# A change to a kernel

A Trainium2 kernel in raw Bass. Each change is traced through the code before it is run; then its result is given, and at the end why.

## The inputs

From the reference program:

~~~python
kernel_name = 'mk_decoder_postln_d2_seqx_r8_577a51'
~~~

The reference program's inputs, by name, type and shape:

~~~text
x: float32 [8, 256, 128]
ctx_1024: float32 [8, 512, 128]
L0_attn_ln_att_g: float32 [128]
L0_attn_ln_att_b: float32 [128]
L0_attn_ln_ffn_g: float32 [128]
L0_attn_ln_ffn_b: float32 [128]
L0_attn_att_time_decay: float32 [128]
L0_attn_att_time_first: float32 [128]
L0_attn_att_mix_k: float32 [128]
L0_attn_att_mix_v: float32 [128]
L0_attn_att_mix_r: float32 [128]
L0_attn_att_wk: float32 [128, 128]
L0_attn_att_wv: float32 [128, 128]
L0_attn_att_wr: float32 [128, 128]
L0_attn_att_wo: float32 [128, 128]
L0_attn_ffn_mix_k: float32 [128]
L0_attn_ffn_mix_r: float32 [128]
L0_attn_ffn_wk: float32 [128, 512]
L0_attn_ffn_wv: float32 [512, 128]
L0_attn_ffn_wr: float32 [128, 128]
L0_xattn_q_w: float32 [128, 128]
L0_xattn_k_w: float32 [128, 128]
L0_xattn_norm_w: float32 [128]
L0_xattn_gate_w: float32 [128, 128]
L0_xattn_gate_b: float32 [128]
L0_ffn_Wr: float32 [8, 128]
L0_ffn_W1: float32 [8, 128, 512]
L0_ffn_b1: float32 [8, 512]
L0_ffn_Wo: float32 [512, 128]
L0_ffn_bo: float32 [128]
L0_ffn_gamma: float32 [128]
L0_ffn_beta: float32 [128]
L1_attn_W_attn: float32 [128, 384]
L1_attn_b_attn: float32 [384]
L1_attn_W_proj: float32 [128, 128]
L1_attn_b_proj: float32 [128]
L1_xattn_Wq: float32 [1024, 128]
L1_xattn_bq: float32 [1024]
L1_xattn_Wk: float32 [1024, 128]
L1_xattn_bk: float32 [1024]
L1_xattn_Wv: float32 [1024, 128]
L1_xattn_bv: float32 [1024]
L1_xattn_Wo: float32 [128, 1024]
L1_ffn_Wr: float32 [128, 8]
L1_ffn_br: float32 [8]
L1_ffn_W1: float32 [8, 128, 512]
L1_ffn_b1: float32 [8, 512]
L1_ffn_W2: float32 [8, 512, 128]
L1_ffn_b2: float32 [8, 128]
~~~

## The kernel

This version passes the check below. Parts that the changes do not touch are left out, as marked.

~~~python
from contextlib import ExitStack
import concourse.bass as bass
from concourse import mybir
F32 = mybir.dt.float32
BF16 = mybir.dt.bfloat16
U32 = mybir.dt.uint32
ALU = mybir.AluOpType
ACT = mybir.ActivationFunctionType
AX = mybir.AxisListType
P = 128
D = 128
BATCH, SEQ, CTX = 8, 256, 512
GROUP = 2
ITERS = BATCH // GROUP
TOK = GROUP * SEQ
TT = TOK // P
QT = SEQ // P
# ... lines 18 to 20 left out
HT = LIN // P
E = 8
# ... lines 23 to 25 left out
XH, DK = 16, 64
PAIRS = XH // 2
CAP = max(1, int(SEQ / E * 1.25))
# ... lines 29 to 31 left out
R_LNG, R_LNB, R_FLNG, R_FLNB, R_DECAY, R_FIRST, R_MK, R_MV, R_MR, R_FMK, R_FMR, R_NORMW = range(12)
R_BATT = 12
R_BQ = 14
R_BK = R_BQ + PAIRS
# ... lines 36 to 52 left out
):
    with ExitStack() as stack:
        def sb(name, shape, dt=F32):
            return stack.enter_context(nc.sbuf_tensor(name, shape, dt))
        def semaphore(name):
            return stack.enter_context(nc.semaphore(name))
        wk, wv, wr, wo = (sb(n, [P, D]) for n in ("wk", "wv", "wr", "wo"))
# ... lines 60 to 88 left out
        before = sb("before", [P, P], BF16)
# ... lines 90 to 122 left out
        X0 = sb("X0", [P, TT, D])
# ... lines 124 to 126 left out
        NHAT = sb("NHAT", [P, TT, D])
# ... lines 128 to 134 left out
        hT = sb("hT", [P, GROUP, SEQ + 1])
        o_max, p_num, q_den = (sb(n, [P, GROUP, SEQ + 1]) for n in ("o_max", "p_num", "q_den"))
        w_bc = sb("w_bc", [P, SEQ])
# ... lines 138 to 146 left out
        prob = att_c(2, CTX + SEQ)
        probT = att_c(2, CTX + SEQ)
# ... lines 149 to 160 left out
        V = sb("V", [P, TT, D])
# ... lines 162 to 174 left out
        OT = sb("OT", [P, TOK])
# ... lines 176 to 199 left out
        zk, zv, zr = by_seq(qT[:, :]), by_seq(kT[:, :]), by_seq(qpT[:, :])
        dT, kS, vS = by_seq(OT[:, :]), by_seq(nT[:, :]), by_seq(flat(V))
# ... lines 202 to 204 left out
        ps = stack.enter_context(nc.psum_tensor("ps", [P, 8, 512], F32))
        def bank(i):
            return ps[:, i, :]
        def tiles(i):
            return ps[:, i, :].rearrange("p (t d) -> p t d", t=TT)
        def seqs(i):
            return ps[:, i, :].rearrange("p (b s) -> p b s", b=GROUP)
# ... lines 212 to 218 left out
        RNS, LNS = 3, 6
        rvar_ready, rrstd_ready = semaphore("rvar_ready"), semaphore("rrstd_ready")
        var_ready, rstd_ready = semaphore("var_ready"), semaphore("rstd_ready")
        p_ready, tnum_ready = semaphore("p_ready"), semaphore("tnum_ready")
        xhat_ready, hT_ps, hT_ready = semaphore("xhat_ready"), semaphore("hT_ps"), semaphore("hT_ready")
        mix_ready, kvr_ps, kvr_ready = semaphore("mix_ready"), semaphore("kvr_ps"), semaphore("kvr_ready")
# ... lines 225 to 246 left out
        xg_ready, g_ready, gT_ps, gT_ready, og_ps = (
            semaphore(n) for n in ("xg_ready", "g_ready", "gT_ps", "gT_ready", "og_ps"))
# ... lines 249 to 253 left out
        q_ready, k_ready = semaphore("q_ready"), semaphore("k_ready")
# ... lines 255 to 281 left out
        for row, v in ((R_LNG, ln_att_g), (R_LNB, ln_att_b), (R_FLNG, ln_ffn_g), (R_FLNB, ln_ffn_b),
                       (R_DECAY, time_decay), (R_FIRST, time_first), (R_MK, mix_k), (R_MV, mix_v),
                       (R_MR, mix_r), (R_FMK, ffn_mix_k), (R_FMR, ffn_mix_r), (R_NORMW, norm_w)):
            rec_loads.append((col_rows[row:row + 1, :], one_row(v)))
        rec_loads += [
# ... lines 287 to 292 left out
            (wk[:, :], att_wk), (wv[:, :], att_wv), (wr[:, :], att_wr), (wo[:, :], att_wo),
            (fwk[:, :], ffn_wk), (fwv[:, :, :], half(ffn_wv, D)), (fwr[:, :], ffn_wr),
        ]
        for i, v in enumerate((gate_b, a1_b[2 * D:3 * D], m0_bo, a1_bp, m0_gamma, m0_beta, norm_w)):
# ... lines 297 to 300 left out
        def col(i):
            return cols[:, i:i + 1]
# ... lines 303 to 305 left out
                weight_turns.append(([xw_raw[:, w, g + i, :] for i in range(4)], xwT[:, w, g:g + 4, :]))
        weight_turns.append(([gw_raw[:, :]], gwT[:, :]))
# ... lines 308 to 314 stand in the diff
        def at(view, it):
            if isinstance(it, int):
# ... lines 317 to 320 left out
        def _(sp):
            def load_x(it):
                sp.dma_start(X0[:, :, :], at(x_v, it)).then_inc(x_loaded, 16)
# ... lines 324 to 329 left out
            for dst, src in rec_loads:
                sp.dma_start(dst, src).then_inc(rec_loaded, 16)
            for dst, src in loads:
                sp.dma_start(dst, src).then_inc(weights_loaded, 16)
# ... lines 334 to 343 left out
        def _(pe):
            def turn(src, b):
                for t in range(TT):
                    last = pe.transpose(ps[:, b, t * P:(t + 1) * P], src[:, t, :], ident[:, :])
                return last
            def turn_x(it, n, layers):
                pe.wait_ge(layer_done, it * LAYERS + layers)
                turn(X, 0).then_inc(xT_ps, 1)
# ... lines 352 to 359 left out
            def set_up(n):
                if n >= SETUP_BANKS:
                    pe.wait_ge(wT_sb, n - SETUP_BANKS + 1)
                b, i = n % SETUP_BANKS, n - N_TURNS
                if n < N_TURNS:
                    for g, src in enumerate(weight_turns[n][0]):
# ... lines 366 to 376 left out
            def turn_ctx(n):
                pe.wait_ge(ctx_loaded, n * 16 + 16)
                for g in range(2):
# ... lines 380 to 392 stand in the diff
            def rec_feed(n):
                pe.wait_ge(mix_ready, n * 5 + 4)
                for h, b in enumerate((6, 7, 5, 6)):
                    if h == 3:
                        pe.wait_ge(kf_relu, n * HT + 1)
                    pe.matmul(bank(b), fwk[:, h * P:(h + 1) * P], zk[:, :, :], start=True, stop=True)\
                        .then_inc(kf_ps, 1)
                pe.wait_ge(mix_ready, n * 5 + 5)
                pe.wait_ge(kf_relu, n * HT + 2)
                token_major(7, zr[:, :, :].rearrange("p b s -> p (b s)"), fwr[:, :]).then_inc(rf_ps, 1)
                pe.wait_ge(kf_ready, n * HT + HT)
                for t in range(TT):
                    for h in range(HT):
                        last = pe.matmul(ps[:, 5, t * D:(t + 1) * D], big2[:, h, t * P:(t + 1) * P],
# ... lines 407 to 421 stand in the diff
                pe.wait_ge(nhat_ready, it + 1)
                turn(NHAT, 1).then_inc(nT_ps, 1)
                pe.wait_ge(nT_ready, it + 1)
                pe.matmul(bank(3), qk_fold[:, :], nT[:, :], start=True, stop=True).then_inc(qp_ps, 1)
                pe.wait_ge(ctxT_ready, it * 2 + 2)
                pe.wait_ge(qp_ready, it + 1)
                def logits(t):
# ... lines 429 to 431 left out
                    pe.matmul(bank(base), q, ctxT[:, b * CTX:(b + 1) * CTX], start=True, stop=True)
                    k0 = b * SEQ + nk - P
                    if tq:
                        pe.matmul(ps[:, base + 1, 0:nk - P], q, nT[:, b * SEQ:k0], start=True, stop=True)
# ... lines 436 to 464 left out
            def mixture_top1(it):
# ... lines 466 to 474 left out
                def pick_rows(e):
                    pe.matmul(bank(3 + e % 2), pick[:, e, :], ohT_bf[:, :], start=True, stop=True)\
# ... lines 477 to 482 left out
                for e in range(E):
                    pe.wait_ge(xe_ready, it * E + e + 1)
                    for h in range(HT):
                        last = pe.matmul(bank(acc[h]), w1a[:, e, h * P:(h + 1) * P], XE[:, e % 2, :],
# ... lines 487 to 489 left out
                    if 1 <= e <= HT:
                        pe.matmul(bank(acc[e - 1]), b1a[:, (e - 1) * P:e * P], ohT[:, :], start=False, stop=False)
# ... lines 492 to 499 left out
            def project_q(it, j, b):
                pe.wait_ge(staged, it * PAIRS + j + 1)
                pe.matmul(bank(b), wq_s[:, :], XT[:, :], start=True, stop=True).then_inc(q_ps, 1)
            def project_k(b, seq):
                pe.matmul(bank(b), wk_s[:, :], ctxT[:, seq * CTX:(seq + 1) * CTX], start=True, stop=True)\
# ... lines 505 to 511 left out
            def sparse_attention(it):
                turn_x(it, 3, 3)
                pe.matmul(bank(1), wattn[:, 0:D], XT[:, :], start=True, stop=True).then_inc(qkv_ps, 1)
                pe.matmul(bank(2), wattn[:, D:2 * D], XT[:, :], start=True, stop=True).then_inc(qkv_ps, 1)
# ... lines 516 to 522 left out
                def scores(hh, u):
                    pe.wait_ge(qm_ready, it * NH + 2 * hh + u + 1)
                    for b in range(GROUP):
                        o = 2 * u + b
                        for tq in range(QT):
                            c = tq * KW
                            k0 = b * SEQ + tq * (SEQ - KW)
                            pe.matmul(ps[:, o, c:c + KW], ident_bf[:, :], sparse[:, c:c + KW], start=True, stop=False)
                            last = pe.matmul(ps[:, o, c:c + KW], qm[:, u, b * SEQ + tq * P:b * SEQ + (tq + 1) * P],
# ... lines 532 to 572 left out
                turn(O, 0).then_inc(oT_ps, 1)
                pe.wait_ge(oT_ready, it + 1)
                token_major(1, OT, wproj[:, :], row_of(V_BPROJ)).then_inc(proj_ps, 1)
                pe.wait_ge(staged, it * PAIRS + 1)
                project_k(6, 0)
# ... lines 578 to 584 stand in the diff
                    if s == 0:
                        pe.wait_ge(q_ready, it * PAIRS + j + 1)
# ... lines 587 to 590 left out
                    pe.matmul(bank(s % 2), QTs[r, u, t * P:(t + 1) * P],
# ... lines 592 to 609 left out
                def turn_context(j):
                    pe.wait_ge(o_ready, it * PAIRS + j + 1)
                    turn(Cx, 6).then_inc(ctT_ps, 1)
                def project_out(j, b):
                    pe.wait_ge(ctT_ready, it * PAIRS + j + 1)
                    for t in range(TT):
                        last = pe.matmul(ps[:, b, t * D:(t + 1) * D], CTs[:, t * P:(t + 1) * P],
                                         xwT[:, 3, bass.ds(j, 1), :], start=True, stop=True)
                    last.then_inc(wo_ps, 1)
                def between_steps(j, s, first, more):
# ... lines 620 to 627 left out
                    if s == 3 and not first:
                        project_out(j - 1, 6)
# ... lines 630 to 638 left out
                def pair(j, u, first=False, more=True):
                    for s in range(NS):
# ... lines 641 to 643 left out
                        if s + 2 < NS:
                            scores(j, u, s + 2)
# ... lines 646 to 651 stand in the diff
                scores(0, 0, 1)
                pair(0, 0, first=True)
                with pe.Fori(0, PAIRS // 2 - 1) as jj:
# ... lines 655 to 662 stand in the diff
                    o = ps[:, 1, t * E:(t + 1) * E]
# ... lines 664 to 671 stand in the diff
                    if t % QT:
                        pe.matmul(o, ones_bf[:, :], A_bf[:, t - 1, :], start=True, stop=False)
# ... lines 674 to 683 left out
                for t in range(TT):
                    for k in range(SB):
# ... lines 686 to 693 stand in the diff
                def up(e):
                    for h in range(HT):
# ... lines 696 to 706 left out
                up(0)
                for e in range(E):
# ... lines 709 to 716 stand in the diff
                        n = min(P, SLOTS - k * P)
                        last = pe.transpose(ps[0:n, b, k * D:(k + 1) * D], yT[:, b, k * P:k * P + n], ident[:, :])
# ... lines 719 to 724 left out
                        last = pe.matmul(ps[:, 4, t * D:(t + 1) * D], combT[0:n, k, t * P:(t + 1) * P],
                                         ySl[0:n, t // QT, k, :], start=(k == 0), stop=(k == SB - 1))
# ... lines 727 to 739 stand in the diff
                group(it)
            group(ITERS - 1, more=False)
        @block.scalar
        def _(act):
            def copy(dst, src):
                return act.activation(dst, src, ACT.Copy)
            def set_up(n):
                act.wait_ge(wT_ps, n + 1)
                b = n % SETUP_BANKS
                if n >= N_TURNS:
                    dst, src = (qk_fold, gamma_bc, beta_bc, normw_bc, bo_bc)[n - N_TURNS][:, :], ps[:, b, 0:D]
                else:
                    srcs, dst = weight_turns[n]
                    src = tiles(b) if len(srcs) == 4 else ps[:, b, 0:srcs[0].shape[0]]
                copy(dst, src).then_inc(wT_sb, 1)
            set_up(0)
            act.wait_ge(wT_sb, 1)
            act.activation(decay_e[:, :], col(R_DECAY), ACT.Exp).then_inc(cols_ready, 1)
            act.wait_ge(cols_ready, 5)
            def x_turned(it, n):
                act.wait_ge(xT_ps, it * 5 + n)
                copy(XT[:, :], bank(0)).then_inc(xT_ready, 1)
            def ctx_turned(n):
# ... lines 763 to 776 stand in the diff
            def rec_receptance(n):
                act.wait_ge(kvr_ps, n * 3 + 3)
                act.activation(rS[:, :, :], seqs(5), ACT.Sigmoid).then_inc(kvr_ready, 1)
            def rec_rectify(n):
                for h, b in enumerate((6, 7, 5, 6)):
                    act.wait_ge(kf_ps, n * HT + h + 1)
                    act.activation(big[:, h, :], bank(b), ACT.Relu).then_inc(kf_relu, 1)
# ... lines 784 to 798 stand in the diff
                for t in range(TT):
                    if t:
                        act.drain()
                    last = act.activation(junk[:, :], X[:, t, :], ACT.Square, scale=float(D) ** -0.5,
# ... lines 803 to 806 left out
                act.activation(nT[:, :], bank(1), ACT.Identity, scale=col(R_NORMW)).then_inc(nT_ready, 1)
                act.wait_ge(qp_ps, it + 1)
                act.activation(qpT[:, :], bank(3), ACT.Copy, scale=float(D) ** -0.5).then_inc(qp_ready, 1)
                def exps(t):
# ... lines 811 to 813 left out
                    act.activation(prob[:, t % 2, 0:n], psf[:, lo:lo + n], ACT.Exp, bias=nmax[:, t:t + 1],
# ... lines 815 to 817 left out
                for t in range(TT):
                    n = CTX + (t % QT + 1) * P
                    act.wait_ge(pT_ps, it * TT + t + 1)
                    copy(probT[:, 0, 0:n], psf[:, 4 * 512:4 * 512 + n]).then_inc(pT_ready, 1)
# ... lines 822 to 825 left out
            def mixture_top1(it):
                x_turned(it, 2)
                act.wait_ge(ohT_ps, it + 1)
                copy(ohT_bf[:, :], ps[0:E, 2, :]).then_inc(ohT_ready, 1)
                copy(ohT[:, :], ps[0:E, 2, :]).then_inc(ohT_ready, 1)
                for h, b in enumerate((5, 6, 7, 0)):
                    act.wait_ge(pre_ps, it * HT + h + 1)
                    act.activation(big[:, h, :], bank(b), ACT.Gelu).then_inc(inter_ready, 1)
            def sparse_attention(it):
                x_turned(it, 3)
                act.wait_ge(qkv_ps, it * 4 + 1)
                act.activation(qT[:, :], bank(1), ACT.Identity, bias=battq_scaled[:, 0:1], scale=float(HD) ** -0.5)\
                    .then_inc(qk_ready, 1)
                act.wait_ge(qkv_ps, it * 4 + 2)
                act.activation(kT[:, :], bank(2), ACT.Identity, bias=col(R_BATT + 1)).then_inc(qk_ready, 1)
                act.wait_ge(qkv_ps, it * 4 + 3)
                copy(V[:, :, :], tiles(3)).then_inc(v_ready, 1)
                def exps(hh, u):
                    act.wait_ge(s_max, it * NH + 2 * hh + u + 1)
                    for t in range(TT):
                        c = (t % QT) * KW
                        last = act.activation(SP_[:, u, t, :], ps[:, 2 * u + t // QT, c:c + KW], ACT.Exp,
                                              bias=snm[:, u, t:t + 1], accum_out=srs[:, u, t:t + 1])
                    last.then_inc(s_exp, 1)
                def turned(hh, u):
                    act.wait_ge(sT_ps, it * NH + 2 * hh + u + 1)
                    copy(spT[:, u, :], bank(4 + u)).then_inc(sT_ready, 1)
# ... lines 853 to 860 left out
                turned(NH // 2 - 1, 1)
                act.wait_ge(gT_ps, it + 1)
# ... lines 863 to 869 stand in the diff
                    act.activation(QTs[:, u, :], bank(b), ACT.Identity, bias=bq_scaled[:, bass.ds(j, 1)],
                                   scale=float(DK) ** -0.5).then_inc(q_ready, 1)
                def keys(j, u, b, seq):
# ... lines 873 to 875 left out
                    act.activation(KTs[:, u, seq * CTX:(seq + 1) * CTX], bank(b), ACT.Identity,
                                   bias=cols[:, bass.ds(R_BK + j, 1)]).then_inc(k_ready, 1)
                def exps(j, u, s):
                    act.wait_ge(c_max, it * (NS * PAIRS) + j * NS + s + 1)
                    act.activation(cprob[:, s % 2, :], bank(s % 2), ACT.Exp, bias=nmax[:, s:s + 1],
                                   accum_out=rsum[:, u, s:s + 1]).then_inc(c_exp, 1)
                def context(j):
                    act.wait_ge(ctT_ps, it * PAIRS + j + 1)
                    act.wait_ge(cols_ready, 5)
                    act.activation(CTs[:, :], bank(6), ACT.Identity, bias=cols[:, bass.ds(R_BV + j, 1)])\
                        .then_inc(ctT_ready, 1)
                def pair(j, u, first=False, more=True):
                    for s in range(NS):
# ... lines 889 to 892 left out
                        if s % 2:
                            act.wait_ge(cT_ps, it * (NS * PAIRS) + j * NS + s + 1)
                            copy(cprobT[:, 1, :], bank(3)).then_inc(cT_odd, 1)
# ... lines 896 to 898 left out
                            context(j - 1)
                        if s == 3 and more:
# ... lines 901 to 906 stand in the diff
                queries(0, 0, 7)
                exps(0, 0, 0)
                pair(0, 0, first=True)
                with act.Fori(0, PAIRS // 2 - 1) as jj:
# ... lines 911 to 923 stand in the diff
                act.wait_ge(combT_ps, it + 1)
                for k in range(SB):
# ... lines 926 to 933 stand in the diff
                    for h in range(HT):
                        last = act.activation(hid[:, e % 2, h, :], ps[:, e % 2, h * W:(h + 1) * W], ACT.Relu,
                                              bias=col(R_B1 + e * HT + h))
                    last.then_inc(hid_ready, 1)
                relu(0)
# ... lines 939 to 952 stand in the diff
                        n = min(P, SLOTS - k * P)
                        last = copy(ySl[0:n, b, k, :], ps[0:n, b, k * D:(k + 1) * D])
# ... lines 955 to 967 stand in the diff
                group(it)
            group(ITERS - 1, more=False)
        @block.gpsimd
        def _(pool):
# ... lines 972 to 998 left out
            for dst, src in ((ident_bf, ident), (causal, causal_f), (before, before_f), (iota_e, iota_ei),
                             (iota_c, iota_ci)):
                pool.tensor_copy(dst[:, :], src[:, :])
# ... lines 1002 to 1004 left out
            def rstd_of(it, n, eps):
                pool.wait_ge(var_ready, it * LNS + n)
                pool.tensor_tensor(vare[:, :], variance, eps[:, :], ALU.add)
                pool.drain()
                pool.tensor_tensor(rstd[:, :], vare[:, :], neg_half[:, :], ALU.pow).then_inc(rstd_ready, 1)
            def rec_rstd(n, k):
                pool.wait_ge(rvar_ready, n * RNS + k)
                pool.tensor_tensor(vare[:, :], variance, eps_ln[:, :], ALU.add)
                pool.drain()
                pool.tensor_tensor(rstd[:, :], vare[:, :], neg_half[:, :], ALU.pow).then_inc(rrstd_ready, 1)
            def rec_numerator(n):
                pool.wait_ge(wkv_exp, n * 4 + 2)
                pool.tensor_tensor(b2v[:, :, :], ex[1][:, :, :], vS[:, :, :], ALU.mult).then_inc(b2v_ready, 1)
                pool.wait_ge(wkv_exp, n * 4 + 4)
                pool.tensor_tensor(bv_[:, :, :], ex[3][:, :, :], vS[:, :, :], ALU.mult)
                pool.wait_ge(p_ready, n + 1)
                pool.tensor_tensor(t_num[:, :, :], ex[2][:, :, :], p_num[:, :, 0:SEQ], ALU.mult)
                pool.drain()
                pool.tensor_tensor(t_num[:, :, :], t_num[:, :, :], bv_[:, :, :], ALU.add)
                pool.drain()
                pool.wait_ge(kvr_ready, n * 3 + 3)
                pool.tensor_tensor(t_num[:, :, :], t_num[:, :, :], rS[:, :, :], ALU.mult).then_inc(tnum_ready, 1)
# ... lines 1027 to 1031 left out
            def group(it, more=True):
                pool.wait_ge(ssq_ready, it + 1)
                pool.tensor_tensor(vare[:, :], ssq[:, :], eps_rms[:, :], ALU.add)
# ... lines 1035 to 1037 left out
                for t in range(TT):
                    last = pool.tensor_tensor(nTok[:, t, :], NHAT[:, t, :], normw_bc[:, :], ALU.mult)
# ... lines 1040 to 1043 left out
                stage(it, 0)
                rstd_of(it, 4, eps_ln)
                with pool.Fori(0, PAIRS - 1) as j:
# ... lines 1047 to 1055 stand in the diff
                if more:
                    rec_rstd(it + 1, 3)
            rec_rstd(0, 1)
            rec_numerator(0)
            rec_rstd(0, 2)
            pool.wait_ge(wT_sb, N_SETUP)
            rec_rstd(0, 3)
# ... lines 1063 to 1066 left out
        def _(dve):
            def moments(src):
                for t in range(TT):
                    dve.bn_stats(bn[:, t, :], src[:, t, :])
                dve.drain()
                for t in range(TT):
                    last = dve.bn_aggr(mv[:, t, :], bn[:, t, :])
                return last
            def normalised(src, dst):
                for t in range(TT):
                    last = dve.tensor_scalar(dst[:, t, :], src[:, t, :], mv[:, t, 0:1], rstd[:, t:t + 1],
                                             ALU.subtract, ALU.mult)
                return last
            def layer_norm(it, n, src, dst):
                moments(src).then_inc(var_ready, 1)
                dve.wait_ge(rstd_ready, it * LNS + n)
                return normalised(src, dst)
            def rec_norm(n, k, src, dst):
# ... lines 1085 to 1099 stand in the diff
            dve.memset(q_den[:, :, 0:1], 0.0)
            dve.memset(w_bc[:, :], 0.0)
            dve.wait_ge(cols_ready, 1)
            dve.tensor_scalar(decay_w[:, :], decay_e[:, :], -1.0, None, ALU.mult).then_inc(cols_ready, 1)
            dve.tensor_scalar(bq_scaled[:, :], cols[:, R_BQ:R_BQ + PAIRS], float(DK) ** -0.5, None, ALU.mult)\
                .then_inc(cols_ready, 1)
            dve.tensor_scalar(battq_scaled[:, :], col(R_BATT), float(HD) ** -0.5, None, ALU.mult)\
                .then_inc(cols_ready, 1)
# ... lines 1108 to 1119 stand in the diff
                    dve.tensor_tensor_scan(o_max[:, b, 1:SEQ + 1], w_bc[:, :], kS[:, b, :], -1e38, ALU.add, ALU.max)
                dve.drain()
                for b in range(GROUP):
                    last = dve.scalar_tensor_tensor(out=ex[0][:, b, :], in0=o_max[:, b, 0:SEQ], scalar=decay_w[:, 0:1],
                                                    in1=o_max[:, b, 1:SEQ + 1], op0=ALU.add, op1=ALU.subtract)
                last.then_inc(wkv_arg, 1)
                dve.tensor_tensor(ex[1][:, :, :], kS[:, :, :], o_max[:, :, 1:SEQ + 1], ALU.subtract)\
                    .then_inc(wkv_arg, 1)
                for b in range(GROUP):
                    dve.scalar_tensor_tensor(out=o_new[:, b, :], in0=kS[:, b, :], scalar=col(R_FIRST),
                                             in1=o_max[:, b, 0:SEQ], op0=ALU.add, op1=ALU.max)
                dve.drain()
                dve.tensor_tensor(ex[2][:, :, :], o_max[:, :, 0:SEQ], o_new[:, :, :], ALU.subtract)\
                    .then_inc(wkv_arg, 1)
                dve.scalar_tensor_tensor(out=ex[3][:, :, :], in0=kS[:, :, :], scalar=col(R_FIRST), in1=o_new[:, :, :],
                                         op0=ALU.add, op1=ALU.subtract).then_inc(wkv_arg, 1)
            def rec_wkv(n):
                dve.wait_ge(wkv_exp, n * 4 + 2)
                for b in range(GROUP):
                    dve.tensor_tensor_scan(q_den[:, b, 1:SEQ + 1], ex[0][:, b, :], ex[1][:, b, :], 0.0, ALU.mult, ALU.add)
                dve.wait_ge(b2v_ready, n + 1)
                for b in range(GROUP):
                    last = dve.tensor_tensor_scan(p_num[:, b, 1:SEQ + 1], ex[0][:, b, :], b2v[:, b, :], 0.0,
                                                  ALU.mult, ALU.add)
# ... lines 1144 to 1146 left out
                dve.tensor_tensor(t_den[:, :, :], ex[2][:, :, :], q_den[:, :, 0:SEQ], ALU.mult)
                dve.drain()
                dve.tensor_tensor(t_den[:, :, :], t_den[:, :, :], ex[3][:, :, :], ALU.add)
# ... lines 1150 to 1153 left out
                dve.tensor_tensor(rec[:, :, :], rec[:, :, :], t_num[:, :, :], ALU.mult).then_inc(wkv_ready, 1)
            def rec_second_norm(n):
                dve.wait_ge(att_ps, n + 1)
# ... lines 1157 to 1165 stand in the diff
                dve.tensor_tensor(X1[:, :, :], X1[:, :, :], X0[:, :, :], ALU.add)
                dve.wait_ge(rf_ready, n + 1)
                dve.wait_ge(ffn_ps, n + 1)
                dve.tensor_tensor(rf[:, :, :], rf[:, :, :], tiles(5), ALU.mult)
                dve.drain()
                dve.tensor_tensor(rf[:, :, :], rf[:, :, :], X1[:, :, :], ALU.add)
# ... lines 1172 to 1182 stand in the diff
                for t in range(TT):
                    last = dve.tensor_scalar(NHAT[:, t, :], X[:, t, :], rstd[:, t:t + 1], None, ALU.mult)
# ... lines 1185 to 1195 left out
                for t in range(TT):
                    dve.scalar_tensor_tensor(out=Y[:, t, :], in0=ps[:, 6, t * D:(t + 1) * D], scalar=rinv[:, t:t + 1],
                                             in1=X[:, t, :], op0=ALU.mult, op1=ALU.subtract)
                dve.drain()
                dve.wait_ge(alpha_ready, it + 1)
                dve.tensor_tensor(Y[:, :, :], Y[:, :, :], alpha[:, :, :], ALU.mult)
                dve.drain()
                dve.scalar_tensor_tensor(out=Y[:, :, :], in0=X[:, :, :], scalar=2.0, in1=Y[:, :, :],
                                         op0=ALU.mult, op1=ALU.add)
                dve.drain()
                layer_norm(it, 1, Y, X).then_inc(layer_done, 1)
            def mixture_top1(it):
# ... lines 1208 to 1222 left out
                for e in range(E):
                    dve.wait_ge(pick_ps, it * E + e + 1)
                    dve.tensor_tensor(XE[:, e % 2, :], XT[:, :], bank(3 + e % 2), ALU.mult).then_inc(xe_ready, 1)
                for t in range(TT):
                    dve.tensor_tensor(NHAT[:, t, :], X[:, t, :], bo_bc[:, :], ALU.add)
                    dve.tensor_tensor(X1[:, t, :], X[:, t, :], beta_bc[:, :], ALU.add)
                dve.drain()
                dve.wait_ge(moe_ps, it + 1)
                dve.tensor_tensor(Y[:, :, :], NHAT[:, :, :], tiles(1), ALU.add)
                dve.drain()
                moments(Y).then_inc(var_ready, 1)
                dve.drain()
                for t in range(TT):
                    dve.scalar_tensor_tensor(out=Y[:, t, :], in0=Y[:, t, :], scalar=mv[:, t, 0:1], in1=gamma_bc[:, :],
                                             op0=ALU.subtract, op1=ALU.mult)
                dve.drain()
                dve.wait_ge(rstd_ready, it * LNS + 2)
                for t in range(TT):
                    dve.scalar_tensor_tensor(out=Y[:, t, :], in0=Y[:, t, :], scalar=rstd[:, t:t + 1], in1=X1[:, t, :],
                                             op0=ALU.mult, op1=ALU.add)
                dve.drain()
                layer_norm(it, 3, Y, X).then_inc(layer_done, 1)
            def sparse_attention(it):
                def mask_head(hh, u):
                    dve.tensor_scalar(qm[:, u, :], qT[:, :], head_mask[:, bass.ds(2 * hh + u, 1)], None, ALU.mult)\
# ... lines 1248 to 1260 left out
                def normalise(hh, u):
                    dve.wait_ge(so_ps, it * NH + 2 * hh + u + 1)
                    dve.tensor_tensor(O[:, :, bass.ds((2 * hh + u) * HD, HD)],
                                      ps[:, 6 + u, 0:TT * HD].rearrange("p (t d) -> p t d", t=TT),
                                      sri[:, u, :].unsqueeze(2).to_broadcast([P, TT, HD]), ALU.mult)\
# ... lines 1266 to 1280 left out
                for b in range(GROUP):
                    last = dve.tensor_copy(XTg[:, b, :, :], XT[:, b * SEQ + P - CB:b * SEQ + P].unsqueeze(1)
# ... lines 1283 to 1288 left out
                dve.tensor_tensor(Vg[:, :, :].rearrange("p b (h d) -> p b h d", h=NH),
                                  ps[:, 4, 0:GROUP * D].rearrange("p (b h d) -> p b h d", b=GROUP, h=NH),
                                  head_mask[:, :].unsqueeze(2).unsqueeze(1).to_broadcast([P, GROUP, NH, HD]), ALU.mult)
# ... lines 1292 to 1300 left out
                dve.tensor_tensor(Og[:, :, :, :], ps[:, 5, 0:GROUP * D].rearrange("p (b h d) -> p b h d", b=GROUP, h=NH),
                                  sri_all[:, :, :].rearrange("p h (b t) -> p b h t", t=QT)[:, :, :, 1:2]
                                  .to_broadcast([P, GROUP, NH, HD]), ALU.mult)
# ... lines 1304 to 1306 left out
                dve.tensor_tensor(second, second, Og[:, :, :, :].rearrange("p b h d -> p b (h d)"), ALU.add)\
                    .then_inc(so_ready, 1)
                dve.wait_ge(proj_ps, it + 1)
# ... lines 1310 to 1316 stand in the diff
                def row_max(j, s):
                    dve.wait_ge(c_ps, it * (NS * PAIRS) + j * NS + s + 1)
                    dve.tensor_reduce(nmax[:, s:s + 1], bank(s % 2), AX.X, ALU.max, negate=True)\
                        .then_inc(c_max, 1)
                def turned(j, s):
                    dve.wait_ge(cT_ps, it * (NS * PAIRS) + j * NS + s + 1)
                    dve.tensor_copy(cprobT[:, 0, :], bank(2)).then_inc(cT_even, 1)
                def normalise(j, u):
                    dve.wait_ge(o_ps, it * PAIRS + j + 1)
                    for h in range(2):
                        last = dve.tensor_tensor(
                            Cx[:, :, h * DK:(h + 1) * DK], tiles(4 + u)[:, :, h * DK:(h + 1) * DK],
                            rinv[:, h * TT:(h + 1) * TT].unsqueeze(2).to_broadcast([P, TT, DK]), ALU.mult)
                    last.then_inc(o_ready, 1)
                def add_projected(j, b):
                    dve.wait_ge(wo_ps, it * PAIRS + j + 1)
                    dve.tensor_tensor(X1[:, :, :], X1[:, :, :], tiles(b), ALU.add).then_inc(wo_added, 1)
                def pair(j, u, first=False, more=True):
                    for s in range(NS):
# ... lines 1336 to 1339 left out
                        if s == 4 and not first:
                            add_projected(j - 1, 6)
# ... lines 1342 to 1344 left out
                            context_values(j + 1, 1 - u, 7, 1)
                        if s + 2 < NS:
# ... lines 1347 to 1352 stand in the diff
                dve.drain()
                dve.tensor_copy(X1[:, :, :], X[:, :, :]).then_inc(wo_added, 1)
# ... lines 1355 to 1359 left out
                with dve.Fori(0, PAIRS // 2 - 1) as jj:
                    pair(2 * jj + 1, 1)
# ... lines 1362 to 1373 stand in the diff
                for t in range(TT):
                    dve.max(top[:, t, :], lg[:, t, :])
                dve.drain()
                dve.tensor_tensor(ex1[:, :, :], lg[:, :, :], top[:, :, 0:1].to_broadcast([P, TT, E]), ALU.subtract)\
# ... lines 1378 to 1387 left out
                dve.tensor_tensor(A[:, :, :], A[:, :, :], onehot[:, :, :], ALU.add)
# ... lines 1389 to 1391 left out
                dve.tensor_reduce(esum[:, :], ex1[:, :, :], AX.X, ALU.add)
# ... lines 1393 to 1395 left out
                dve.tensor_tensor(ex1[:, :, :], ex1[:, :, :], einv[:, :].unsqueeze(2).to_broadcast([P, TT, E]), ALU.mult)
                dve.wait_ge(pos_ps, it + 1)
                dve.scalar_tensor_tensor(out=posA[:, :, :], in0=ps[:, 2, 0:TT * E].rearrange("p (t e) -> p t e", t=TT),
                                         scalar=1.0, in1=A[:, :, :], op0=ALU.add, op1=ALU.mult)
# ... lines 1400 to 1408 left out
                dve.drain()
                for t in range(TT):
# ... lines 1411 to 1420 stand in the diff
                layer_norm(it, 6, Y, Y).then_inc(layer_done, 1)
                if more:
                    rec_feed(it + 1)
            def group(it, more=True):
# ... lines 1425 to 1431 stand in the diff
                group(it)
            group(ITERS - 1, more=False)
_INS = [
# ... lines 1435 to 1444 left out
def kernel(**inputs):
# ... lines 1446 to 1455 left out
    out = nc.dram_tensor("out_0_dram", (BATCH, SEQ, D), F32, kind="ExternalOutput").ap()
# ... lines 1457 to 1459 left out
~~~

## The check

Each version is built for the chip and then run in the instruction-level simulator with its race detector on. The run must end, and the outputs must be finite and agree with the reference within bounds. A version can fail by a data race, a semaphore race, a deadlock, NaN or inf, wrong values, a read of memory that it has not written, or a refusal by the build. The simulator fills memory that was never written with NaN and refuses most reads of bytes that still belong to an earlier tile.

## Change 1, to the kernel above

~~~diff
--- before.py
+++ after.py
@@ -308,7 +308,7 @@
         weight_turns.append(([wr0_raw[:, :]], wr0T[:, :]))
         N_TURNS = len(weight_turns)
         N_SETUP = N_TURNS + 5
-        SETUP_BANKS = 5
+        SETUP_BANKS = 4
         x_v = x.rearrange("(i b) (t p) d -> i p (b t) d", b=GROUP, p=P)
         out_v = out.rearrange("(i b) (t p) d -> i p (b t) d", b=GROUP, p=P)
         ctx_v = ctx_in.rearrange("(i b) (t p) d -> i p (b t) d", b=GROUP, p=P)
@@ -380,13 +380,13 @@
                     for i in range(4):
                         last = pe.transpose(ps[:, 2 + g, i * P:(i + 1) * P], ctx[:, 4 * g + i, :], ident[:, :])
                     last.then_inc(ctxT_ps, 1)
-            def rec_turn(n, k):
+            def rec_turn(n, k, b):
                 pe.wait_ge(xhat_ready, n * 2 + k)
-                turn(NHAT, 5).then_inc(hT_ps, 1)
-            def rec_project(n):
-                for i, (z, w, b) in enumerate(((zk, wk, 6), (zv, wv, 7), (zr, wr, 5))):
-                    pe.wait_ge(mix_ready, n * 5 + i + 1)
-                    pe.matmul(bank(b), w[:, :], z[:, :, :], start=True, stop=True).then_inc(kvr_ps, 1)
+                turn(NHAT, b).then_inc(hT_ps, 1)
+            def rec_project(n, i, b):
+                z, w = ((zk, wk), (zv, wv), (zr, wr))[i]
+                pe.wait_ge(mix_ready, n * 5 + i + 1)
+                pe.matmul(bank(b), w[:, :], z[:, :, :], start=True, stop=True).then_inc(kvr_ps, 1)
             def rec_attend(n):
                 pe.wait_ge(wkv_ready, n + 1)
                 token_major(6, rec[:, :, :].rearrange("p b s -> p (b s)"), wo[:, :]).then_inc(att_ps, 1)
@@ -407,15 +407,17 @@
                                          fwv[:, h, :], start=(h == 0), stop=(h == HT - 1))
                 last.then_inc(ffn_ps, 1)
             def first_recurrent(n):
-                rec_turn(n, 1)
-                rec_project(n)
+                rec_turn(n, 1, 5)
+                rec_project(n, 0, 4)
+                rec_project(n, 1, 7)
+                rec_project(n, 2, 5)
                 pe.wait_ge(weights_loaded, 16 * len(loads))
                 for i in range(1, N_SETUP):
                     set_up(i)
                 pe.wait_ge(wT_sb, N_SETUP)
                 rec_attend(n)
                 turn_ctx(n)
-                rec_turn(n, 2)
+                rec_turn(n, 2, 5)
                 rec_feed(n)
             def memory(it):
                 turn_x(it, 1, 1)
@@ -578,7 +580,7 @@
                 project_k(3, 1)
                 project_v(0, 4, 0)
                 project_v(0, 5, 1)
-            def cross_attention(it):
+            def cross_attention(it, more_groups=True):
                 turn_x(it, 4, 4)
                 def scores(j, u, s):
                     h, t = s // TT, s % TT
@@ -646,6 +648,11 @@
                         elif more:
                             scores(j + 1, 1 - u, s + 2 - NS)
                         between_steps(j, s, first, more)
+                        if more_groups and not more:
+                            if s == 2:
+                                rec_turn(it + 1, 1, 7)
+                            if s == 6:
+                                rec_project(it + 1, 0, 4)
                     values(j, u, NS - 1).then_inc(o_ps, 1)
                 project_q(it, 0, 7)
                 scores(0, 0, 0)
@@ -655,8 +662,12 @@
                     pair(2 * jj + 1, 1)
                     pair(2 * jj + 2, 0)
                 pair(PAIRS - 1, 1, more=False)
+                if more_groups:
+                    rec_project(it + 1, 1, 7)
                 turn_context(PAIRS - 1)
-                project_out(PAIRS - 1, 7)
+                if more_groups:
+                    rec_project(it + 1, 2, 5)
+                project_out(PAIRS - 1, 3)
             def mixture_top2(it, more=True):
                 turn_x(it, 5, 5)
                 for t in range(TT):
@@ -664,8 +675,6 @@
                     pe.matmul(o, ones[0:1, :], rows[0:1, V_BR:V_BR + E], start=True, stop=False)
                     last = pe.matmul(o, XT[:, t * P:(t + 1) * P], wr1[:, :], start=False, stop=True)
                 last.then_inc(r1_ps, 1)
-                if more:
-                    rec_turn(it + 1, 1)
                 pe.wait_ge(two_hot, it + 1)
                 for t in range(TT):
                     o = ps[:, 2, t * E:(t + 1) * E]
@@ -686,8 +695,6 @@
                         n = min(P, SLOTS - k * P)
                         last = pe.transpose(ps[0:n, k, t * P:(t + 1) * P], comb[:, t, k * P:k * P + n], ident[:, :])
                 last.then_inc(combT_ps, 1)
-                if more:
-                    rec_project(it + 1)
                 pe.wait_ge(xb_ready, it * GROUP + GROUP)
                 pe.wait_ge(combT_ready, it + 1)
                 W = GROUP * CAP
@@ -709,8 +716,10 @@
                     if e + 1 < E:
                         up(e + 1)
                     down(e)
+                    if more and e == E - 3:
+                        rec_attend(it + 1)
                 if more:
-                    rec_attend(it + 1)
+                    rec_turn(it + 1, 2, 5)
                 pe.wait_ge(y_ready, it * E + E)
                 for b in range(GROUP):
                     for k in range(SB):
@@ -727,13 +736,12 @@
                 last.then_inc(comb_ps, 1)
                 if more:
                     turn_ctx(it + 1)
-                    rec_turn(it + 1, 2)
                     rec_feed(it + 1)
             def group(it, more=True):
                 memory(it)
                 mixture_top1(it)
                 sparse_attention(it)
-                cross_attention(it)
+                cross_attention(it, more)
                 mixture_top2(it, more)
             first_recurrent(0)
             with pe.Fori(0, ITERS - 1) as it:
@@ -763,14 +771,13 @@
                 for g in range(2):
                     act.wait_ge(ctxT_ps, n * 2 + g + 1)
                     copy(ctxT[:, g * 512:(g + 1) * 512], bank(2 + g)).then_inc(ctxT_ready, 1)
-            def rec_turned(n, k, scale, shift):
+            def rec_turned(n, k, b, scale, shift):
                 act.wait_ge(hT_ps, n * 2 + k)
-                act.activation(hT[:, :, 1:SEQ + 1], seqs(5), ACT.Identity, bias=col(shift), scale=col(scale))\
+                act.activation(hT[:, :, 1:SEQ + 1], seqs(b), ACT.Identity, bias=col(shift), scale=col(scale))\
                     .then_inc(hT_ready, 1)
-            def rec_projected(n):
-                for i, (dst, b) in enumerate(((kS, 6), (vS, 7))):
-                    act.wait_ge(kvr_ps, n * 3 + i + 1)
-                    copy(dst[:, :, :], seqs(b)).then_inc(kvr_ready, 1)
+            def rec_projected(n, i):
+                act.wait_ge(kvr_ps, n * 3 + i + 1)
+                copy((kS, vS)[i][:, :, :], seqs((4, 7)[i])).then_inc(kvr_ready, 1)
             def rec_exp(n, i):
                 act.wait_ge(wkv_arg, n * 4 + i + 1)
                 act.activation(ex[i][:, :, :], ex[i][:, :, :], ACT.Exp).then_inc(wkv_exp, 1)
@@ -784,15 +791,16 @@
                 act.wait_ge(rf_ps, n + 1)
                 act.activation(rf[:, :, :], tiles(7), ACT.Sigmoid).then_inc(rf_ready, 1)
             def first_recurrent(n):
-                rec_turned(n, 1, R_LNG, R_LNB)
-                rec_projected(n)
+                rec_turned(n, 1, 5, R_LNG, R_LNB)
+                rec_projected(n, 0)
+                rec_projected(n, 1)
                 for i in range(4):
                     rec_exp(n, i)
                 rec_receptance(n)
                 for i in range(1, N_SETUP):
                     set_up(i)
                 ctx_turned(n)
-                rec_turned(n, 2, R_FLNG, R_FLNB)
+                rec_turned(n, 2, 5, R_FLNG, R_FLNB)
                 rec_rectify(n)
             def memory(it):
                 act.wait_ge(layer_done, it * LAYERS + 1)
@@ -863,7 +871,7 @@
                 copy(GT[:, :, :], ps[:, 4, 0:GROUP * P].rearrange("p (b q) -> p b q", b=GROUP)).then_inc(gT_ready, 1)
                 act.wait_ge(oT_ps, it + 1)
                 copy(OT[:, :], bank(0)).then_inc(oT_ready, 1)
-            def cross_attention(it):
+            def cross_attention(it, more_groups=True):
                 def queries(j, u, b):
                     act.wait_ge(q_ps, it * PAIRS + j + 1)
                     act.wait_ge(cols_ready, 5)
@@ -901,6 +909,11 @@
                             keys(j + 1, 1 - u, 7, 0)
                         if s == 5 and more:
                             keys(j + 1, 1 - u, 7, 1)
+                        if more_groups and not more:
+                            if s == 3:
+                                rec_turned(it + 1, 1, 7, R_LNG, R_LNB)
+                            if s == 7:
+                                rec_projected(it + 1, 0)
                 keys(0, 0, 6, 0)
                 keys(0, 0, 3, 1)
                 x_turned(it, 4)
@@ -911,13 +924,18 @@
                     pair(2 * jj + 1, 1)
                     pair(2 * jj + 2, 0)
                 pair(PAIRS - 1, 1, more=False)
+                if more_groups:
+                    rec_projected(it + 1, 1)
                 context(PAIRS - 1)
             def mixture_top2(it, more=True):
                 x_turned(it, 5)
                 if more:
-                    rec_turned(it + 1, 1, R_LNG, R_LNB)
+                    for i in range(4):
+                        rec_exp(it + 1, i)
                 act.wait_ge(e1_arg, it + 1)
                 act.activation(ex1[:, :, :], ex1[:, :, :], ACT.Exp).then_inc(e1_exp, 1)
+                if more:
+                    rec_receptance(it + 1)
                 for b in range(GROUP):
                     act.wait_ge(xb_ps, it * GROUP + b + 1)
                     copy(xb[:, b, :], ps[:, 3 + b, 0:SLOTS]).then_inc(xb_ready, 1)
@@ -926,8 +944,6 @@
                     n = min(P, SLOTS - k * P)
                     last = copy(combT[0:n, k, :], ps[0:n, k, :])
                 last.then_inc(combT_ready, 1)
-                if more:
-                    rec_projected(it + 1)
                 W = GROUP * CAP
                 def relu(e):
                     act.wait_ge(hid_ps, it * E + e + 1)
@@ -939,14 +955,12 @@
                 for e in range(E):
                     if e + 1 < E:
                         relu(e + 1)
-                    if more and e < 4:
-                        rec_exp(it + 1, e)
-                    if more and e == 4:
-                        rec_receptance(it + 1)
                     act.wait_ge(y_ps, it * E + e + 1)
                     act.activation(yT[:, :, e * CAP:(e + 1) * CAP],
                                    ps[:, 2 + e % 2, 0:W].rearrange("p (b c) -> p b c", b=GROUP),
                                    ACT.Identity, bias=col(R_B2 + e)).then_inc(y_ready, 1)
+                if more:
+                    rec_turned(it + 1, 2, 5, R_FLNG, R_FLNB)
                 for b in range(GROUP):
                     act.wait_ge(ysl_ps, it * GROUP + b + 1)
                     for k in range(SB):
@@ -955,13 +969,12 @@
                     last.then_inc(ysl_ready, 1)
                 if more:
                     ctx_turned(it + 1)
-                    rec_turned(it + 1, 2, R_FLNG, R_FLNB)
                     rec_rectify(it + 1)
             def group(it, more=True):
                 memory(it)
                 mixture_top1(it)
                 sparse_attention(it)
-                cross_attention(it)
+                cross_attention(it, more)
                 mixture_top2(it, more)
             first_recurrent(0)
             with act.Fori(0, ITERS - 1) as it:
@@ -1047,9 +1060,10 @@
                     pool.wait_ge(q_ps, it * PAIRS + j + 1)
                     pool.wait_ge(k_ps, it * (2 * PAIRS) + 2 * j + 2)
                     stage(it, j + 1)
+                if more:
+                    rec_rstd(it + 1, 1)
                 rstd_of(it, 5, eps_ln)
                 if more:
-                    rec_rstd(it + 1, 1)
                     rec_numerator(it + 1)
                     rec_rstd(it + 1, 2)
                 rstd_of(it, 6, eps_ln)
@@ -1085,15 +1099,14 @@
                 moments(src).then_inc(rvar_ready, 1)
                 dve.wait_ge(rrstd_ready, n * RNS + k)
                 return normalised(src, dst)
-            def token_shift(rows_of):
-                now, prev = hT[:, :, 1:SEQ + 1], hT[:, :, 0:SEQ]
-                dve.tensor_tensor(dT[:, :, :], now, prev, ALU.subtract)
-                dve.drain()
-                for z, r in rows_of:
-                    for b in range(GROUP):
-                        last = dve.scalar_tensor_tensor(out=z[:, b, :], in0=dT[:, b, :], scalar=col(r),
-                                                        in1=hT[:, b, 0:SEQ], op0=ALU.mult, op1=ALU.add)
-                    last.then_inc(mix_ready, 1)
+            def token_change():
+                dve.tensor_tensor(dT[:, :, :], hT[:, :, 1:SEQ + 1], hT[:, :, 0:SEQ], ALU.subtract)
+                dve.drain()
+            def token_shift(z, r):
+                for b in range(GROUP):
+                    last = dve.scalar_tensor_tensor(out=z[:, b, :], in0=dT[:, b, :], scalar=col(r),
+                                                    in1=hT[:, b, 0:SEQ], op0=ALU.mult, op1=ALU.add)
+                last.then_inc(mix_ready, 1)
             dve.memset(hT[:, :, 0:1], 0.0).then_inc(out_stored, 1)
             dve.memset(o_max[:, :, 0:1], -1e38).then_inc(so_ready, 1)
             dve.memset(p_num[:, :, 0:1], 0.0).then_inc(so_ready, 1)
@@ -1108,12 +1121,19 @@
             dve.drain()
             dve.tensor_scalar(w_bc[:, :], w_bc[:, :], decay_w[:, 0:1], None, ALU.add).then_inc(cols_ready, 1)
             dve.drain()
-            def rec_first_norm(n):
+            def rec_first_moments(n):
                 dve.wait_ge(x_loaded, n * 16 + 16)
-                rec_norm(n, 1, X0, NHAT).then_inc(xhat_ready, 1)
-            def rec_shift(n):
+                moments(X0).then_inc(rvar_ready, 1)
+            def rec_first_normalised(n):
+                dve.wait_ge(rrstd_ready, n * RNS + 1)
+                normalised(X0, NHAT).then_inc(xhat_ready, 1)
+            def rec_key_mix(n):
                 dve.wait_ge(hT_ready, n * 2 + 1)
-                token_shift(((zk, R_MK), (zv, R_MV), (zr, R_MR)))
+                token_change()
+                token_shift(zk, R_MK)
+            def rec_value_mix():
+                token_shift(zv, R_MV)
+                token_shift(zr, R_MR)
             def rec_exponents(n):
                 dve.wait_ge(kvr_ready, n * 3 + 1)
                 for b in range(GROUP):
@@ -1157,9 +1177,12 @@
                 dve.tensor_tensor(X1[:, :, :], X0[:, :, :], tiles(6), ALU.add)
                 dve.drain()
                 rec_norm(n, 2, X1, NHAT).then_inc(xhat_ready, 1)
+            def rec_feed_mix(n):
+                dve.wait_ge(hT_ready, n * 2 + 2)
+                token_change()
+                token_shift(zk, R_FMK)
+                token_shift(zr, R_FMR)
             def rec_feed(n):
-                dve.wait_ge(hT_ready, n * 2 + 2)
-                token_shift(((zk, R_FMK), (zr, R_FMR)))
                 for h in range(HT):
                     dve.wait_ge(kf_relu, n * HT + h + 1)
                     dve.tensor_tensor(big2[:, h, :], big[:, h, :], big[:, h, :], ALU.mult).then_inc(kf_ready, 1)
@@ -1172,11 +1195,14 @@
                 dve.drain()
                 rec_norm(n, 3, rf, X).then_inc(layer_done, 1)
             def recurrent(n):
-                rec_first_norm(n)
-                rec_shift(n)
+                rec_first_moments(n)
+                rec_first_normalised(n)
+                rec_key_mix(n)
+                rec_value_mix()
                 rec_exponents(n)
                 rec_wkv(n)
                 rec_second_norm(n)
+                rec_feed_mix(n)
                 rec_feed(n)
             def memory(it):
                 dve.wait_ge(rms_ready, it + 1)
@@ -1310,7 +1336,7 @@
                 dve.tensor_tensor(Y[:, :, :], X[:, :, :], tiles(1), ALU.add)
                 dve.drain()
                 layer_norm(it, 4, Y, X).then_inc(layer_done, 1)
-            def cross_attention(it):
+            def cross_attention(it, more_groups=True):
                 def context_values(j, u, b, seq):
                     dve.wait_ge(vx_ps, it * (2 * PAIRS) + 2 * j + seq + 1)
                     dve.tensor_copy(Vx[u][:, seq * KT:(seq + 1) * KT, :], tiles(b)).then_inc(vx_ready, 1)
@@ -1347,6 +1373,15 @@
                             row_max(j, s + 2)
                         elif more:
                             row_max(j + 1, s + 2 - NS)
+                        if more_groups and not more:
+                            if s == 0:
+                                rec_first_moments(it + 1)
+                            if s == 1:
+                                rec_first_normalised(it + 1)
+                            if s == 4:
+                                rec_key_mix(it + 1)
+                            if s == 5:
+                                rec_value_mix()
                     dve.wait_ge(c_exp, it * (NS * PAIRS) + (j + 1) * NS)
                     dve.reciprocal(rinv[:, :], rsum[:, u, :])
                     dve.drain()
@@ -1362,12 +1397,12 @@
                     pair(2 * jj + 2, 0)
                 pair(PAIRS - 1, 1, more=False)
                 normalise(PAIRS - 1, 1)
-                add_projected(PAIRS - 1, 7)
+                add_projected(PAIRS - 1, 3)
                 dve.drain()
                 layer_norm(it, 5, X1, X).then_inc(layer_done, 1)
             def mixture_top2(it, more=True):
                 if more:
-                    rec_first_norm(it + 1)
+                    rec_exponents(it + 1)
                 dve.wait_ge(r1_ps, it + 1)
                 dve.tensor_copy(lg[:, :, :], ps[:, 1, 0:TT * E].rearrange("p (t e) -> p t e", t=TT))
                 dve.drain()
@@ -1411,10 +1446,9 @@
                     last = dve.tensor_tensor(slots(comb, t), slots(disp, t), per_expert(ex1, t), ALU.mult)
                 last.then_inc(comb_ready, 1)
                 if more:
-                    rec_shift(it + 1)
-                    rec_exponents(it + 1)
                     rec_wkv(it + 1)
                     rec_second_norm(it + 1)
+                    rec_feed_mix(it + 1)
                 dve.wait_ge(comb_ps, it + 1)
                 dve.tensor_tensor(Y[:, :, :], X[:, :, :], tiles(4), ALU.add)
                 dve.drain()
@@ -1425,7 +1459,7 @@
                 memory(it)
                 mixture_top1(it)
                 sparse_attention(it)
-                cross_attention(it)
+                cross_attention(it, more)
                 mixture_top2(it, more)
             recurrent(0)
             with dve.Fori(0, ITERS - 1) as it:
~~~

### Trace

1. Inventory, in diff order.
- `SETUP_BANKS` goes from 5 to 4.
- PE `rec_turn` takes a bank; `rec_project` issues one projection into a given bank (4, 7, 5 instead of 6, 7, 5).
- PE `first_recurrent` follows suit.
- PE `cross_attention`: in the last pair, `rec_turn` on bank 7 at s=2 and the key projection on bank 4 at s=6. After the pair, value on bank 7 and receptance on bank 5; the last `project_out` moves from bank 7 to 3.
- PE `mixture_top2`: the turn and projections leave, `rec_attend` moves to e = E-3 = 5, and the second turn precedes the `y_ready` wait.
- ACT: `rec_turned` takes a bank and `rec_projected` is split. hT is copied at s=3, kS at s=7, vS after the pair. The exps and receptance move to the start of top2, the second hT copy to after the experts.
- Pool: `rec_rstd(it + 1, 1)` goes ahead of `rstd_of(it, 5)`.
- DVE: norm and mixes are split over s=0, 1, 4, 5. `rec_exponents` opens top2, `rec_feed_mix` follows the second norm, and `add_projected` reads bank 3.

2. Setup. `b = n % SETUP_BANKS` is computed alike on PE and ACT. PE at n=4 waits `wT_sb >= 1`, n=5 waits 2: each reuse of banks 0 to 3 follows its copy. Does setup touch bank 4 while kS leaves it? With four banks it stays in 0..3, and recurrent work in 4, 5, 7. In bank 5, receptance follows the turned hT: PE waits `mix_ready >= 3`, produced after `hT_ready >= 1`, so ACT has read it. Value into 7 is a first use. ACT reaches `rec_receptance` before setup copies, as before. `rec_attend` writes 6, untouched so far.

3. Bank 7 at s=2 of the last pair. Its last user is pair PAIRS-2: keys (ACT) and `context_values(j + 1, 1 - u, 7, 1)` (DVE). PE waits `xhat_ready >= n*2+1`, incremented by DVE at s=1 of the last pair, behind that copy on a strict FIFO queue. Keys reads carry `k_ready`, and the later value projection into the same bank 7 went through PE after them. The exact PE waits are left out. The `more` guards leave no keys or context values in 7 during the last pair.

4. Bank 4 at s=6. Pair PAIRS-2 has u=0, so its context sits in 4 and DVE `normalise` reads it, then increments `o_ready`. PE at s=3 runs `project_out(j - 1, 6)`, which waits `ctT_ready`. That needs `turn_context(j-1)`, which waits `o_ready`. So the read ended before s=6. The last pair writes its context in bank 5. Next, bank 4 is rewritten by the xb matmuls after `two_hot`. DVE gives that after `rec_exponents`, which waited `kvr_ready >= n*3+1`. Closed.

5. Banks 7, 5 and 3 after the pair. Value into 7: `mix_ready >= n*5+2` follows `hT_ready`, so ACT's read is over. Receptance into 5: `turn_context(PAIRS-1)` has just waited for `o_ready` of the last pair, so DVE has left bank 5. `project_out` into 3: the odd probabilities of s=7 were copied by ACT with `cT_odd`. The PE wait inside `values` is left out, but `ctT_ready` of the last pair is signalled by ACT later in its queue than that copy, and `project_out` waits for it. Bank 3 is read by `add_projected` before layer norm 5, whose `layer_done` PE awaits in `turn_x(it, 5, 5)`; xb may then use 3. The Trainium skill's PSUM page asks that different engines stay ordered per bank and quadrant; these chains do so.

6. Does the last pair deadlock? DVE s=0 does moments. At s=1 it waits `rrstd_ready >= n*3+1`. Pool has finished its `Fori(0, PAIRS - 1)` staging once q_ps and k_ps for pair PAIRS-2 have arrived, before this pair, then runs `rec_rstd`. PE s=2 gets xhat. ACT s=3 gets `hT_ps`. DVE s=4 gets `hT_ready`, mixes, and PE s=6 gets `mix_ready`; ACT s=7 gets `kvr_ps`. Each consumer is at a later step than its producer. DVE at s=1 already holds row_max 3, and at s=4 row_max 6, so ACT and PE run ahead. `x_loaded` depends on SP lines left out; if `load_x(it + 1)` waited on layer 5, this would hang. Nothing printed shows that.

7. Counts. `mix_ready`: 1+2+2 = 5 per n. `kvr_ready`: kS, vS, rS in order. `hT_ps`: 2 per n. `rvar_ready`: 3 per n, Pool order rec1, ln5, rec2, ln6, rec3 against DVE order rec1, ln5, rec2, ln6, rec3. The shared `mv`, `rstd` and `vare` therefore hold one norm at a time: `normalised(X0, NHAT)` at s=1 precedes ln5's `var_ready`.

8. Top2 order. DVE `rec_exponents` waits kS, already produced. ACT takes `x_turned(5)`, then the four exps, each wkv_arg given without a wait on ACT. Then `e1_exp` after DVE's router, then receptance, whose `kvr_ps` came in cross attention. Pool `rec_numerator` needs `wkv_exp`, then `p_ready` from DVE's `rec_wkv`. PE at e=5 waits `wkv_ready`; DVE needs no expert for it, and ACT waits only on y and hid that PE has issued or will issue. PE then turns xhat 2; DVE had `att_ps`. ACT copies hT after its last y, and DVE mixes before `comb_ps`. PE needs ACT's ySl, not DVE. No cycle.

9. Second turn in bank 5 against ACT's receptance read: xhat 2 follows wkv_ready, which follows `tnum_ready`, and Pool waited `kvr_ready >= n*3+3`. Closed. zk and zr rewritten by the feed mix: the projections that read them had `kvr_ps`, seen through that same chain. hT rewritten: DVE's first mixes precede xhat 2.

10. Buffers written earlier. dT is OT: PE's `token_major(1, OT...)` raised `proj_ps`, awaited by DVE in sparse attention. zk, zv, zr are qT, kT, qpT, dead after sparse attention and memory. kS is nT, read only in memory. vS is V, read by PE in sparse attention. NHAT's PE and Pool readers are in memory, and DVE's read in top1 is before. X1 is not touched early. Same-engine reads after writes: `token_change` ends in `drain`, so s=5 reads of dT are safe; `moments` has its drain and mv is read after the Pool round trip.

11. Do ex, o_new, b2v, rS share bytes with router temporaries? Their declarations are left out. ex is now live from the start of top2 through the router, where earlier it began after `comb_ready`. An alias with `disp` or `posA` would corrupt values. Likewise for OT, qT, kT or nT against cross-attention tiles. The printed `sb` lines for OT, V and NHAT are separate tensors; the rest cannot be settled.

12. Final group: `more_groups` is False, so no recurrent step is issued on any engine. `add_projected` and `project_out` both use bank 3 there.

13. Weighing. No printed line gives a fault. The riskiest new access is PE's write of bank 7 at s=2, closed by `pe.wait_ge(xhat_ready, n * 2 + k)`. The remaining danger is an unseen alias of ex, or the SP load condition. The forecast is that it will pass.

Verdict before the run: it passes the check (chance of passing: 80 in 100).

### Result

The version passed the check.

## Why change 1 passed

A near version failed with a data race:

~~~text
PsumBankConflict: PSUM bank conflict (core 0): PE WRITE(ps) and the earlier Activation READ(ps) both use PSUM bank 4, partitions 0-31, and nothing orders them: the earlier instruction is Activation instruction #4 and engine PE is only synchronized with Activation instructions through #3.
Prior Instruction I-2808 : ACT Activation wait:S[kvr_ps]>=1 out=[dt.float32@nT_set:[[512, 128], [1, 512]]] in=[dt.float32@ps_set+2048:[[4096, 128], [1, 512]], 0, 1, 0] func=ActivationFunctionType.Copy  update:S[kvr_ready]++1
[cut]
~~~

From that version to this one:

~~~diff
--- before.py
+++ after.py
@@ -309,5 +309,5 @@
         N_TURNS = len(weight_turns)
         N_SETUP = N_TURNS + 5
-        SETUP_BANKS = 5
+        SETUP_BANKS = 4
         x_v = x.rearrange("(i b) (t p) d -> i p (b t) d", b=GROUP, p=P)
         out_v = out.rearrange("(i b) (t p) d -> i p (b t) d", b=GROUP, p=P)
~~~

The easiest place to break is bank 4 in `first_recurrent`. The change moves the first key projection there, `rec_project(n, 0, 4)`, and ACT copies it out with `copy((kS, vS)[i][:, :, :], seqs((4, 7)[i]))`.

PE does not wait for that copy. Its next waits are `mix_ready` 2 and 3, `weights_loaded`, then setup. The mix waits order PE only behind ACT's earlier hT copy. With `SETUP_BANKS = 4`, `b = n % SETUP_BANKS` keeps setup in banks 0 to 3, and n=4 goes to bank 0 after `wT_sb >= 1`.

In the near version, `SETUP_BANKS = 5` sends n=4 to bank 4, and `if n >= SETUP_BANKS` is false, so there is no wait. The message names this read: wait `kvr_ps>=1`, source offset 2048 elements (4 times 512), update `kvr_ready`. It is ACT instruction #4 after the setup copy, the Exp and the hT copy, and PE is synchronised through #3. The PE write is cut from the message; it is likely the n=4 setup turn.

The rule is in the message and in the Trainium skill's PSUM page: two engines on one bank and quadrant must be ordered. The kernel before the change also had five setup banks, but its key projection used bank 6, outside them.

On a chip. No chip run of this version is shown, and a pass in the simulator leaves that open.

The trace in hindsight. The forecast was right. Step 2 decided it: "With four banks it stays in 0..3, and recurrent work in 4, 5, 7", the separation that the near version lacks.

Step 8 is loose in "each wkv_arg given without a wait on ACT". No wait on ACT stands between the four, but, as the step's own "waits kS" says, `rec_exponents` opens with `dve.wait_ge(kvr_ready, n * 3 + 1)`, which ACT increments. It makes no cycle, because ACT does so at s=7 of the last pair.

Step 13 ranked the bank 7 turn as riskiest, and the run points to bank 4 instead. Steps 3 and 9 leaned partly on waits that are left out. Step 6's SP load condition and step 11's aliasing were left open. The pass settles both for the checker: no hang, and no alias that raced or spoiled the values.

To carry over. When a PSUM result moves to another bank, check every rotating user of that bank, including a one-time setup loop whose first trips skip the wait, for an order behind the reader.
